# A change to a kernel

A Trainium2 kernel in Tile for eight cores. Each change is traced through the code before it is run; then its result is given, and at the end why.

## The inputs

From the reference program:

~~~python
kernel_name = 'mk_sandwich_d1_jaxref_r4_15874d'
~~~

The reference program's inputs, by name, type and shape, before any split over the cores:

~~~text
L0_attn_x: bfloat16 [4, 512, 1024]
L0_attn_w_qkv: bfloat16 [1536, 1024]
L0_attn_b_qkv: bfloat16 [1536]
L0_attn_w_o: bfloat16 [1024, 1024]
L0_attn_b_o: bfloat16 [1024]
L0_ffn_gate_w: bfloat16 [8, 1024]
L0_ffn_base_w: bfloat16 [1024, 1024]
L0_ffn_base_b: bfloat16 [1024]
L0_ffn_lora_A: bfloat16 [8, 16, 1024]
L0_ffn_lora_B: bfloat16 [8, 1024, 16]
~~~

## The kernel

This version passes the check below. Parts that the changes do not touch are left out, as marked.

~~~python
import math
from contextlib import ExitStack
import ml_dtypes
import numpy as np
import concourse.bass as bass
import concourse.tile as tile
from concourse import mybir
from concourse.kernels.custom_comms.operand import DstId, remote_transfer
from concourse.libnrt import (
    PhysicalAddress,
    get_dma_mask_from_physical,
    logical_to_physical_core_id,
)
BF = mybir.dt.bfloat16
F32 = mybir.dt.float32
ACT = mybir.ActivationFunctionType
ALU = mybir.AluOpType
AX = mybir.AxisListType
GROUPS = [list(range(8))]
EPS = 1e-5
def input_shard_spec():
    return {
        "L0_attn_x": (("core_a", "core_b"), None, None),
        "L0_attn_w_o": (("core_a", "core_b", "hbm"), None),
        "L0_ffn_base_w": (("core_a", "core_b", "hbm"), None),
        "L0_ffn_lora_A": (("core_a", "core_b", "hbm"), None, None),
        "L0_ffn_lora_B": (None, ("core_a", "core_b", "hbm"), None),
    }
# ... lines 29 to 47 left out
C_ID, C_PERM, C_ONE, C_COS, C_SIN, C_BLK, C_END = np.cumsum(
    [0, 128, 128, 128, 512, 512, 4]
).tolist()
SAFE = 63.0
def kernel(tc, ins, outs):
# ... lines 53 to 60 left out
    scale = 1.0 / math.sqrt(32.0)
    of = out.rearrange("b s d -> (b s) d")
# ... lines 63 to 72 left out
    ):
        ea = early.enter_context(tc.sbuf_pool(name="ea", bufs=1))
        wk = early.enter_context(tc.sbuf_pool(name="wk", bufs=2))
        nc.scalar.preload_act_table_set("natural_log_exp_and_others")
        xs = ea.tile([128, 4, 1024], BF, name="xs")
        ct = sb.tile([128, C_END], BF, name="ct")
        wq = ea.tile([128, 6, 1024], BF, name="wq")
        wor = ea.tile([128, 1024], BF, name="wor")
        wbs = ea.tile([128, 1024], BF, name="wbs")
        las = ea.tile([16, 1024], BF, name="las")
        lbs = ea.tile([128, 8, 16], BF, name="lbs")
        gws = ea.tile([8, 1024], BF, name="gws")
        brq = ea.tile([1, 768], BF, name="brq")
        brow = ea.tile([1, 512], BF, name="brow")
        brows = sb.tile([128, 2, 1024], BF, name="brows")
        xo = sb.tile([128, 2, 1024], BF, name="xo")
        def load_x(t, eng):
            eng.dma_start(out=xs[:, t, :], in_=x[0, t * 128 : (t + 1) * 128, :])
        def load_q(g):
            rows = w_qkv[bass.ds(hs_sp * 512, 512), :]
            nc.sync.dma_start(
                out=wq[:, g, :],
                in_=rows.rearrange("(j g d) i -> g j d i", j=4, g=4)[g],
            )
        epst = sb.tile([128, 1], F32, name="epst")
        warm = ea.tile([128, 512], BF, name="warm")
        nc.gpsimd.memset(warm[:], 1.0)
        nc.gpsimd.memset(epst[:], EPS)
        minus = sb.tile([128, 128], BF, name="minus")
        nc.gpsimd.memset(minus[:], -1.0)
        load_x(0, nc.sync)
        load_x(1, nc.scalar)
        nc.scalar.dma_start(out=ct[:, 0:C_COS], in_=ctab[:, 0:C_COS])
        load_x(2, nc.sync)
        load_x(3, nc.scalar)
        for i in range(2):
            nc.sync.dma_start(
                out=wq[:, 4 + i, :],
                in_=w_qkv[bass.ds(hs_sp * 128 + 1024 + 256 * i, 128), :],
            )
        load_q(0)
        nc.sync.dma_start(out=ct[:, C_COS:], in_=ctab[:, C_COS:C_END])
        for g in range(1, 4):
            load_q(g)
        nc.sync.dma_start(out=wor[:], in_=w_o[:, :])
        nc.sync.dma_start(out=wbs[:], in_=base_w[:, :])
        nc.sync.dma_start(
            out=xo[:],
            in_=x[0, bass.ds(hs_sp * 256, 256), :].rearrange("(t p) d -> p t d", t=2),
        )
# ... lines 123 to 132 left out
        nc.gpsimd.dma_start(out=lbs[:], in_=lora_B[:, :, :].rearrange("e o r -> o e r"))
        for i, b in enumerate((b_o, base_b)):
            nc.gpsimd.dma_start(
                out=brows[:, i, :], in_=b[:].unsqueeze(0).to_broadcast([128, 1024])
            )
        ident = ct[:, C_ID : C_ID + 128]
        pack_o = ea.tile([128, 1024], BF, name="pack_o")
        pack_f = ea.tile([128, 1280], BF, name="pack_f")
        ag_o = sb.tile([128, 8, 1024], BF, name="ag_o")
        ag_f = sb.tile([128, 8, 1280], BF, name="ag_f")
        xa = sb.tile([128, 4, 256], BF, name="xa")
        gath = [sb.tile([128, 7, 512], BF, name=f"gath{t}") for t in range(4)]
        cc = es.enter_context(
            tc.collective(
                replica_groups=GROUPS,
                shared_outs=[ag_o[:], ag_f[:]]
                + [xa[:]]
                + [a[:] for a in gath],
                sems=7,
            )
        )
        s_ago, s_agf = cc.sems[0:2]
        s_xa, s_out = cc.sems[2], cc.sems[3:7]
        def mm(o, l, r, start=True, stop=True):
            nc.tensor.matmul(o, l, r, start=start, stop=stop, skip_group_check=True)
        def rsqrt(var, scl, name):
            rs = wk.tile([128, 2], F32, name="rs_" + name)
            nc.scalar.activation(
                out=rs[:, 0:1], in_=var, func=ACT.Ln, bias=epst[:], scale=scl
            )
            nc.scalar.activation(
                out=rs[:, 1:2], in_=rs[:, 0:1], func=ACT.Exp, scale=-0.5
            )
            return rs[:, 1:2]
        def ln_stats(halves, name):
            st = wk.tile([128, 2, 6], F32, name="st_" + name)
            for i, h in enumerate(halves):
                nc.vector.bn_stats(out=st[:, i, :], in_=h)
            mv = wk.tile([128, 2], F32, name="mv_" + name)
            nc.vector.bn_aggr(out=mv[:], in_=st[:].rearrange("p a b -> p (a b)"))
            return mv[:, 0:1], rsqrt(mv[:, 1:2], 1.0, name)
        kz = [ea.tile([128, 512], BF, name=f"kz{j}") for j in range(4)]
        wos = ea.tile([128, 2, 4, 128], BF, name="wos")
        iota = sb.tile([128, 8], F32, name="iota")
        xT = ea.tile([128, 8, 512], BF, name="xT")
        wqT = [ea.tile([128, 8, 128], BF, name=f"wqT{i}") for i in range(6)]
        vs = ea.tile([128, 4, 4, 33], BF, name="vs")
        bcol = sb.tile([128, 6], F32, name="bcol")
        qk = [ea.tile([128, 512], BF, name=f"qk{g}") for g in range(4)]
        sq = [ea.tile([128, 512], BF, name=f"sq{g}") for g in range(5)]
        cosT, sinT = ct[:, C_COS : C_COS + 512], ct[:, C_SIN : C_SIN + 512]
        def evac(eng, dst, src):
            if eng == "act":
                nc.scalar.copy(out=dst, in_=src)
            else:
                nc.vector.tensor_copy(out=dst, in_=src)
        def turn(src, dst, eng, tag="t"):
            pt = ps.tile(
                [128, 8, 128], BF, name="pt", tag=tag, bufs=2 if tag == "t" else 1
            )
            for kt in range(8):
                nc.tensor.transpose(pt[:, kt, :], src(kt), ident)
            evac(eng, dst, pt[:])
        def turn_q(i, eng, tag="t"):
            turn(lambda kt: wq[:, i, kt * 128 : (kt + 1) * 128], wqT[i][:], eng, tag)
        xl, mr = {}, {}
        def stats1(t):
            mr[t] = ln_stats([xs[:, t, 0:512], xs[:, t, 512:1024]], "ln1")
        def norm1(t):
            xl[t] = wk.tile([128, 1024], BF, name="xl")
            nc.vector.tensor_scalar(
                out=xl[t][:], in0=xs[:, t, :], scalar1=mr[t][0], scalar2=mr[t][1],
                op0=ALU.subtract, op1=ALU.mult,
            )
        def turn_x(t, eng):
            turn(
                lambda kt: xl[t][:, kt * 128 : (kt + 1) * 128],
                xT[:, :, t * 128 : (t + 1) * 128], eng,
            )
        def proj_mm(pq, g, h, first):
            hs = slice(h * 256, (h + 1) * 256)
            for kt in range(8):
                mm(pq[:, hs], wqT[g][:, kt, :], xT[:, kt, hs], first and kt == 0, kt == 7)
        def rope_in(pq, g, eng):
            qb = wk.tile([128, 512], BF, name="qb", bufs=3)
            if eng == "act":
                nc.scalar.activation(
                    out=qb[:], in_=pq, func=ACT.Identity, bias=bcol[:, g : g + 1]
                )
            else:
                nc.vector.tensor_scalar(
                    out=qb[:], in0=pq, scalar1=bcol[:, g : g + 1], scalar2=None,
                    op0=ALU.add,
                )
            return qb
        def rope_turn(qb):
            pr = ps.tile([128, 512], F32, name="pr", tag="t")
            mm(pr[:], ct[:, C_PERM : C_PERM + 128], qb[:])
            return pr
        def rope_cos(qb, eng):
            t1 = wk.tile([128, 512], BF, name="t1", bufs=3)
            eng.tensor_mul(out=t1[:], in0=qb[:], in1=cosT)
            return t1
        def rope_sin(pr):
            t2 = wk.tile([128, 512], BF, name="t2", bufs=3)
            nc.vector.tensor_mul(out=t2[:], in0=pr[:], in1=sinT)
            return t2
        def rope_sum(g, t1, t2, js=None):
            if g < 4:
                nc.vector.tensor_add(out=qk[g][:], in0=t1[:], in1=t2[:])
                return
            for j in js:
                r = slice(32 * j, 32 * j + 32)
                nc.vector.tensor_add(out=kz[j][r, :], in0=t1[r, :], in1=t2[r, :])
        def square(g, qb):
            nc.gpsimd.tensor_mul(out=sq[g][:], in0=qb[:], in1=qb[:])
        def big():
            return ps.tile([128, 2, 512], F32, name="pqb", tag="big")[:, 0, :]
        with tc.manual_schedule(
            engines={
# ... lines 253 to 255 left out
        ):
            hs_pe = nc.tensor.partition_id() % 2
            wz = ps.tile([128, 512], F32, name="wz", tag="t")
            for i in range(9):
                mm(wz[:], warm[:, 0:128], warm[:])
            for j in range(4):
                nc.gpsimd.memset(kz[j][:], 0.0)
            nc.gpsimd.memset(vs[:, :, :, 32], 1.0)
            nc.gpsimd.iota(
                iota[:], pattern=[[1, 8]], base=0, channel_multiplier=0,
                allow_small_or_imprecise_dtypes=True,
            )
            nc.gpsimd.tensor_copy(
# ... lines 269 to 271 left out
            def idle(n):
                wz = ps.tile([128, 512], F32, name="wz", tag="t")
                for i in range(n):
                    mm(wz[:], warm[:, 0:128], warm[:])
            stats1(0)
            stats1(1)
# ... lines 278 to 289 left out
            pb = ps.tile([128, 6], F32, name="pb", tag="t")
            one1 = ct[0:1, C_ONE : C_ONE + 1]
            for g in range(4):
                mm(pb[:, g : g + 1], brow[:, g * 128 : (g + 1) * 128], one1)
            for i in range(2):
                mm(pb[:, 4 + i : 5 + i], brq[:, 512 + 128 * i : 640 + 128 * i], one1)
            pqk, pq0 = big(), big()
            nc.vector.tensor_copy(out=bcol[:], in_=pb[:])
            proj_mm(pqk, 4, 0, True)
            turn_q(0, "act", "o1")
            proj_mm(pqk, 4, 1, False)
            qbk = rope_in(pqk, 4, "act")
            t1k = rope_cos(qbk, nc.gpsimd)
            proj_mm(pq0, 0, 0, True)
            proj_mm(pq0, 0, 1, False)
            prk = rope_turn(qbk)
            qb0 = rope_in(pq0, 0, "act")
# ... lines 307 to 311 left out
            t2q = rope_sin(prq)
            rope_sum(0, t1q, t2q)
            rope_sum(4, t1k, t2k, (2, 3))
            square(4, qbk)
            square(0, qb0)
            turn_q(1, "act", "o1")
            turn_q(2, "act")
            turn_q(3, "act")
        def project(g, n):
            pq = ps.tile([128, 512], F32, name="pq", tag="t")
            for kt in range(8):
                mm(pq[:], wqT[g][:, kt, :], xT[:, kt, :], kt == 0, kt == 7)
                if kt % n == n - 1 and kt < 7:
                    yield
            qb = rope_in(pq[:], g, "dve")
            square(g, qb)
            t1 = rope_cos(qb, nc.vector)
            yield
            yield
            rope_sum(g, t1, rope_sin(rope_turn(qb)))
        wbc = ea.tile([128, 1024], BF, name="wbc")
        def centre():
            st = wk.tile([128, 2, 6], F32, name="st_b")
            for i in range(2):
                nc.vector.bn_stats(out=st[:, i, :], in_=wbs[:, i * 512 : (i + 1) * 512])
            mv = wk.tile([128, 2], F32, name="mv_b")
            nc.vector.bn_aggr(out=mv[:], in_=st[:].rearrange("p a b -> p (a b)"))
            nc.vector.tensor_scalar(
                out=wbc[:], in0=wbs[:], scalar1=mv[:, 0:1], scalar2=None,
                op0=ALU.subtract,
            )
        def packs():
            for a in range(2):
                nc.gpsimd.tensor_copy(
                    out=wos[:, a, :, :].rearrange("p g (j d) -> p g j d", j=4),
                    in_=wor[:, a * 512 : (a + 1) * 512].rearrange(
                        "p (j g d) -> p g j d", j=4, g=4
                    ),
                )
            turn(
                lambda i: wos[:, i // 4, i % 4, :],
                pack_o[:].rearrange("p (a b) -> p a b", a=8), "dve",
            )
            cc.remote_dma_broadcast_einops(
                ag_o[:], pack_o[:], remote_sem=s_ago, repeat="R p f -> S p R f"
            )
            yield
            turn(
                lambda kt: wbc[:, kt * 128 : (kt + 1) * 128],
                pack_f[:, 0:1024].rearrange("p (a b) -> p a b", a=8), "dve",
            )
            yield
            pt = ps.tile([128, 8, 128], BF, name="pt", tag="t")
            for kt in range(8):
                nc.tensor.transpose(
                    pt[:, 0, kt * 16 : (kt + 1) * 16],
                    las[:, kt * 128 : (kt + 1) * 128], ident[0:16, 0:16],
                )
                nc.tensor.transpose(
                    pt[:, 2, kt * 8 : (kt + 1) * 8],
                    gws[:, kt * 128 : (kt + 1) * 128], ident[0:8, 0:8],
                )
            nc.tensor.transpose(pt[:, 1, :], lbs[:].rearrange("p e r -> p (e r)"), ident)
            nc.vector.tensor_copy(
                out=pack_f[:, 1024:1280], in_=pt[:, 0:2, :].rearrange("p a b -> p (a b)")
            )
            nc.vector.tensor_copy(
                out=gT[:].rearrange("p a b -> p (a b)"), in_=pt[:, 2, 0:64]
            )
            cc.remote_dma_broadcast_einops(
                ag_f[:], pack_f[:], remote_sem=s_agf, repeat="R p f -> S p R f"
            )
            cc.wait_inc(s_ago, 16, acquire=[ag_o[:]])
            cc.wait_inc(s_agf, 16, acquire=[ag_f[:]])
        gT = sb.tile([128, 8, 8], BF, name="gT")
        aT = ea.tile([128, 2, 4, 256], BF, name="aT")
        def row_max(q, mT, mpad, cs):
            m32 = wk.tile([128, 4, 4], F32, name="m32", bufs=1)
            for qt in range(4):
                w = (qt + 1) * 128
                for j in range(4):
                    s = ps.tile([128, 512], F32, name="s", tag="t")
                    mm(s[:, 0:w], q[:, qt * 128 : w], kz[j][:, 0:w])
                    junk = wk.tile([128, 512], BF, name="junk", bufs=1)
# ... lines 396 to 404 left out
            pm = ps.tile([128, 512], BF, name="pm", tag="t")
# ... lines 406 to 410 left out
        def scores(q, kt, jp, mT=None, cs=None):
            q0 = kt * 128
            w = 512 - q0
            pT = wk.tile([128, 2, 512], BF, name="pT", bufs=6)
            if mT is None:
                st = ps.tile([128, 2, 512], F32, name="st", tag="big")
            for jj in range(2):
                j = jp * 2 + jj
                if mT is not None:
                    s1 = ps.tile([128, 512], F32, name="s1", tag="t")
                    mm(s1[:, 0:w], kz[j][:, q0 : q0 + 128], q[:, q0:512], True, False)
                    mm(
                        s1[:, 0:w], cs[:, 512 + 128 * j : 640 + 128 * j],
                        mT[:, q0:512], False, True,
                    )
                    nc.scalar.activation(
                        out=pT[:, jj, 0:w], in_=s1[:, 0:w], func=ACT.Exp, scale=scale
                    )
                else:
                    mm(st[:, jj, 0:w], kz[j][:, q0 : q0 + 128], q[:, q0:512])
            if mT is None:
                nc.scalar.activation(
                    out=pT[:, :, 0:w], in_=st[:, :, 0:w], func=ACT.Exp, scale=scale
                )
            nc.gpsimd.affine_select(
                out=pT[:, :, 0:128], in_=pT[:, :, 0:128], pattern=[[0, 2], [1, 128]],
                compare_op=ALU.is_ge, fill=0.0, base=0, channel_multiplier=-1,
            )
            return pT
        def new_po():
            po = [ps.tile([128, 512], F32, name="po", tag=f"o{h}", bufs=1) for h in range(2)]
            return [t[:, 0:264].rearrange("p (t j e) -> p t j e", t=2, j=4) for t in po]
        def weigh(po, kt, jp, pT):
            for jj in range(2):
                j = jp * 2 + jj
                for qt in range(kt, 4):
                    mm(
                        po[qt // 2][:, qt % 2, j, 0:33],
                        pT[:, jj, (qt - kt) * 128 : (qt - kt + 1) * 128],
                        vs[:, kt, j, :],
                        kt == 0 and j == 0 and qt % 2 == 0, kt == qt,
                    )
        def normalise(po, h):
            rz = wk.tile([128, 2, 4], F32, name="rz")
            am = wk.tile([128, 2, 4, 32], BF, name="am")
            nc.vector.reciprocal(out=rz[:], in_=po[h][:, :, :, 32])
            nc.vector.tensor_mul(
                out=am[:], in0=po[h][:, :, :, 0:32],
                in1=rz[:].unsqueeze(3).to_broadcast([128, 2, 4, 32]),
            )
            return am
        def flip(dst, am):
            pa = ps.tile([128, 2, 128], BF, name="pa", tag="t")
            for i in range(2):
                nc.tensor.transpose(
                    pa[:, i, :], am[:, i, :, :].rearrange("p j d -> p (j d)"), ident
                )
            nc.vector.tensor_scalar(
                out=dst, in0=pa[:].rearrange("p a b -> p (a b)"),
                scalar1=bcol[:, 5:6], scalar2=None, op0=ALU.add,
            )
        def check_norms():
            pn = ps.tile([128, 5, 4, 4], F32, name="pn", tag="t")
# ... lines 474 to 480 left out
            n2 = sb.tile([128, 2], BF, name="n2")
# ... lines 482 to 490 left out
            pn2 = ps.tile([1, 2, 128], BF, name="pn2", tag="t")
            for i in range(2):
                nc.tensor.transpose(pn2[:, i, :], n2[:, i : i + 1], ident)
            nm = sb.tile([1, 2], F32, name="nm")
            nc.vector.tensor_reduce(out=nm[:], in_=pn2[:], axis=AX.X, op=ALU.max)
            bound = sb.tile([1, 1], F32, name="bound")
# ... lines 497 to 501 left out
        flag = sb.tile([1, 1], mybir.dt.int32, name="flag")
        def halves(tag):
            if tag == "o":
                return [
                    ps.tile([128, 512], F32, name="pbo", tag=f"o{n}", bufs=1)[:]
                    for n in range(2)
                ]
            b = ps.tile([128, 2, 512], F32, name="pbig", tag=tag)
            return [b[:, n, :] for n in range(2)]
        def wo_bias(py):
            for n in range(2):
                mm(py[n], ident, brows[:, 0, n * 512 : (n + 1) * 512], True, False)
        def wo_part(py, lhs, half, g, last):
            for n in range(2):
                mm(
                    py[n].rearrange("p (r o) -> p r o", r=4), lhs,
                    ag_o[:, 4 * n : 4 * n + 4, bass.ds((half * 4 + g) * 128, 128)],
                    False, last,
                )
        def wo_own(py, t, g):
            wo_part(
                py,
                aT[:, bass.ds(hs_pe, 1), g, t * 128 : (t + 1) * 128].rearrange(
                    "p a b -> p (a b)"
                ),
                hs_pe, g, False,
            )
        def wo_other(py, t, g):
            wo_part(py, xa[:, g, t * 128 : (t + 1) * 128], 1 - hs_pe, g, g == 3)
        steps = [(g, kt, jp) for g in range(4) for kt in range(4) for jp in range(2)]
        def chain(*gens):
            for g in gens:
                yield from g
                yield
# ... lines 536 to 540 left out
        ):
            pTs, pos, flips = {}, {}, []
            def step_scores(i):
                g, kt, jp = steps[i]
                return scores(qk[g][:], kt, jp)
            centre()
            for i in (0, 1):
                pTs[i] = step_scores(i)
            pv = ps.tile([128, 4, 128], F32, name="pv", tag="o0", bufs=1)
            for t in range(4):
                for kt in range(8):
                    mm(
                        pv[:, t, :], xT[:, kt, t * 128 : (t + 1) * 128],
                        wqT[5][:, kt, :], t == 0 and kt == 0, kt == 7,
                    )
            nc.vector.tensor_copy(
                out=vs[:, :, :, 0:32], in_=pv[:].rearrange("p t (j d) -> p t j d", j=4)
            )
            def weigh_step(i):
                g, kt, jp = steps[i]
                if g not in pos:
                    pos[g] = new_po()
                weigh(pos[g], kt, jp, pTs.pop(i))
                if jp == 1 and kt % 2:
                    flips.append((i + 3, aT[:, kt // 2, g, :], normalise(pos[g], kt // 2)))
            for i in range(len(steps)):
                if i + 2 < len(steps):
                    pTs[i + 2] = step_scores(i + 2)
                if i:
                    weigh_step(i - 1)
                next(extra, None)
                while flips and flips[0][0] <= i:
                    flip(*flips.pop(0)[1:])
            for _ in extra:
                pass
            py0 = halves("big")
            wo_bias(py0)
            wo_own(py0, 0, 0)
            unsafe = nc.values_load(flag[:], min_val=0, max_val=1)
            weigh_step(len(steps) - 1)
            early_g = (0, 1)
            for g in early_g[1:]:
                wo_own(py0, 0, g)
            for f in flips:
                flip(*f[1:])
        with tc.If(unsafe > 0):
            cs = ea.tile([128, 1024], BF, name="cs")
            nc.sync.dma_start(out=cs[:], in_=ctab[:, C_END:])
            mT = ea.tile([128, 512], BF, name="mT")
            mpad = ea.tile([128, 4, 128], BF, name="mpad")
            nc.gpsimd.memset(mpad[:], 0.0)
            qg = ea.tile([128, 512], BF, name="qg")
            ag = ea.tile([128, 2, 256], BF, name="ag")
            qa = ea.tile([128, 4, 512], BF, name="qa")
            for g in range(4):
                nc.vector.tensor_copy(out=qa[:, g, :], in_=qk[g][:])
            with tc.For_i(0, 4, 1) as g:
# ... lines 598 to 610 left out
                )
            wo_bias(py0)
            for g in early_g:
                wo_own(py0, 0, g)
        for arm in tc.SwitchCoreId([mybir.EngineType.Pool], n=128):
            rank = arm.logical % 8
            base = arm.logical - rank
            dst = logical_to_physical_core_id(
                base + (rank ^ 1), arm.node_id_4, trn_type="TRN2"
            )
            pa = PhysicalAddress.from_phys(dst)
            free = get_dma_mask_from_physical(arm.pa.phys, dst)
            engines = [e for e in range(16) if free >> e & 1]
            cc.remote_dma_fused(
                [
                    remote_transfer(
                        dst_ids=[DstId(rid=pa.rid, pnc=pa.pnc)],
                        dma_engine_mask=sum(1 << e for e in engines[8 * i : 8 * i + 8]),
                        remote_sem=s_xa.sem,
                        src=aT[:, ~rank & 1, 2 * i : 2 * i + 2, :].rearrange(
                            "p a b -> p (a b)"
                        ),
                        dst=xa[:, 2 * i : 2 * i + 2, :].rearrange("p a b -> p (a b)"),
                    )
                    for i in range(2)
                ]
            )
        cc.wait_inc(s_xa, 16, acquire=[xa[:]])
        def store(ob, t, n):
            for arm in tc.SwitchCoreId(
                [mybir.EngineType.Pool, mybir.EngineType.SP], n=128
            ):
                rank = arm.logical % 8
                if rank:
                    dst = logical_to_physical_core_id(
                        arm.logical - rank, arm.node_id_4, trn_type="TRN2"
                    )
                    pa = PhysicalAddress.from_phys(dst)
                    cc.remote_dma_fused(
                        [
                            remote_transfer(
                                dst_ids=[DstId(rid=pa.rid, pnc=pa.pnc)],
                                dma_engine_mask=get_dma_mask_from_physical(
                                    arm.pa.phys, dst
                                ),
                                remote_sem=s_out[2 * t + n].sem,
                                src=ob,
                                dst=gath[2 * t + n][:, rank - 1, :],
                            )
                        ]
                    )
                else:
                    senders = (
                        logical_to_physical_core_id(
                            arm.logical + r, arm.node_id_4, trn_type="TRN2"
                        )
                        for r in range(1, 8)
                    )
                    cc.wait_inc(
                        s_out[2 * t + n],
                        sum(
                            bin(get_dma_mask_from_physical(p, arm.pa.phys)).count("1")
                            for p in senders
                        ),
                        acquire=[gath[2 * t + n][:]],
                    )
                    nc.sync.dma_start(out=of[t * 128 : (t + 1) * 128, n * 512 : (n + 1) * 512], in_=ob)
                    nc.sync.dma_start(
                        out=of[256:, n * 512 : (n + 1) * 512].rearrange("(r t p) d -> t p r d", r=7, t=2)[t],
                        in_=gath[2 * t + n][:],
                    )
        pys = [py0, None]
        c = [{}, {}]
        def rstd_of(var, bias, name):
            rs = wk.tile([128, 2], F32, name="rs_" + name)
            nc.scalar.activation(out=rs[:, 0:1], in_=var, func=ACT.Ln, bias=bias)
            nc.scalar.activation(
                out=rs[:, 1:2], in_=rs[:, 0:1], func=ACT.Exp, scale=-0.5
            )
            return rs
        def stats(parts, name):
            st = wk.tile([128, 2, 6], F32, name="st_" + name)
            for i, h in enumerate(parts):
                nc.vector.bn_stats(out=st[:, i, :], in_=h)
            mv = wk.tile([128, 2], F32, name="mv_" + name)
            nc.vector.bn_aggr(out=mv[:], in_=st[:].rearrange("p a b -> p (a b)"))
            return mv
        def stats_y(t):
            c[t]["mv1"] = stats(pys[t], "lny")
            c[t]["rs1"] = rstd_of(c[t]["mv1"][:, 1:2], epst[:], "lny")
        def residual(t):
            x1 = c[t]["x1"] = wk.tile([128, 1024], BF, name="x1")
            for n in range(2):
                ns = slice(n * 512, (n + 1) * 512)
                nc.vector.scalar_tensor_tensor(
                    out=x1[:, ns], in0=pys[t][n], scalar=c[t]["rs1"][:, 1:2],
                    in1=xo[:, t, ns], op0=ALU.mult, op1=ALU.add,
                )
        def turn_x1(t):
            x2T = c[t]["x2T"] = [
                wk.tile([128, 4, 128], BF, name=f"x2T{n}") for n in range(2)
            ]
            for n in range(2):
                pt = ps.tile([128, 4, 128], BF, name="pt", tag="t")
                for i in range(4):
                    kt = 4 * n + i
                    nc.tensor.transpose(
                        pt[:, i, :], c[t]["x1"][:, kt * 128 : (kt + 1) * 128], ident
                    )
                nc.scalar.copy(out=x2T[n][:], in_=pt[:])
        def x2(t, kt):
            return c[t]["x2T"][kt // 4][:, kt % 4, :]
        def small_mm(t):
            pl = c[t]["pl"] = ps.tile([128, 136], F32, name="pl", tag=f"o{t}", bufs=1)
            for kt in range(8):
                mm(pl[:, 128:136], x2(t, kt), gT[:, kt, :], kt == 0, kt == 7)
                mm(
                    pl[:, 0:128].rearrange("p (e r) -> p e r", e=8), x2(t, kt),
                    ag_f[:, :, 1024 + kt * 16 : 1024 + kt * 16 + 16], False, kt == 7,
                )
        def stats_x(t):
            x1 = c[t]["x1"]
            mv = c[t]["mv2"] = stats([x1[:, 0:512], x1[:, 512:1024]], "ln2")
            rs = c[t]["rs2"] = rstd_of(mv[:, 1:2], epst[:], "ln2")
            sd = wk.tile([128, 1], F32, name="sd")
            nc.scalar.activation(out=sd[:], in_=rs[:, 0:1], func=ACT.Exp, scale=0.5)
            dg = c[t]["dg"] = wk.tile([128, 128], BF, name="dg")
            nc.scalar.mul(out=dg[:], in_=ident, mul=sd[:])
            e2 = c[t]["e2"] = wk.tile([128, 1], F32, name="e2")
            nc.vector.tensor_scalar(
                out=e2[:], in0=mv[:, 1:2], scalar1=EPS, scalar2=EPS,
                op0=ALU.add, op1=ALU.mult,
            )
            ps1 = c[t]["ps1"] = wk.tile([128, 1], F32, name="ps1")
            nc.vector.tensor_scalar(
                out=ps1[:], in0=c[t]["mv1"][:, 0:1], scalar1=c[t]["rs1"][:, 1:2],
                scalar2=-1.0, op0=ALU.mult, op1=ALU.mult,
            )
        def route(t):
            pc = wk.tile([128, 136], F32, name="pc")
            nc.vector.scalar_tensor_tensor(
                out=pc[:], in0=nsum[:], scalar=c[t]["mv2"][:, 0:1], in1=c[t]["pl"][:],
                op0=ALU.mult, op1=ALU.add,
            )
            lg = pc[:, 128:136]
            mx = wk.tile([128, 8], F32, name="mx")
            nc.vector.max(out=mx[:], in_=lg)
            gsc = wk.tile([128, 4], F32, name="gsc")
            nc.vector.tensor_sub(out=gsc[:, 0:1], in0=mx[:, 1:2], in1=mx[:, 0:1])
            nc.scalar.activation(
                out=gsc[:, 1:2], in_=gsc[:, 0:1], func=ACT.Exp,
                scale=c[t]["rs2"][:, 1:2],
            )
            ix = wk.tile([128, 8], mybir.dt.uint32, name="ix")
            nc.vector.max_index(out=ix[:], in_max=mx[:], in_values=lg)
            ixf = wk.tile([128, 2], F32, name="ixf")
            nc.vector.tensor_copy(out=ixf[:], in_=ix[:, 0:2])
            nc.vector.tensor_scalar(
                out=gsc[:, 2:3], in0=gsc[:, 1:2], scalar1=0.5, scalar2=0.5,
                op0=ALU.mult, op1=ALU.add,
            )
            wf = wk.tile([128, 2, 8], F32, name="wf")
            nc.vector.tensor_scalar(
                out=wf[:, 1, :], in0=iota[:], scalar1=ixf[:, 1:2],
                scalar2=gsc[:, 1:2], op0=ALU.is_equal, op1=ALU.mult,
            )
            nc.vector.reciprocal(out=gsc[:, 3:4], in_=gsc[:, 2:3])
            nc.vector.scalar_tensor_tensor(
                out=wf[:, 0, :], in0=iota[:], scalar=ixf[:, 0:1], in1=wf[:, 1, :],
                op0=ALU.is_equal, op1=ALU.add,
            )
            hs = c[t]["hs"] = wk.tile([128, 8, 16], BF, name="hs")
            nc.vector.scalar_tensor_tensor(
                out=hs[:], in0=pc[:, 0:128].rearrange("p (e r) -> p e r", e=8),
                scalar=gsc[:, 3:4],
                in1=wf[:, 0, :].unsqueeze(2).to_broadcast([128, 8, 16]),
                op0=ALU.mult, op1=ALU.mult,
            )
        def base_mm(t, n):
            if n == 0:
                c[t]["pf"] = halves("big")
            pf = c[t]["pf"]
            o3 = pf[n].rearrange("p (r o) -> p r o", r=4)
            for kt in range(8):
                mm(
                    o3, x2(t, kt),
                    ag_f[:, 4 * n : 4 * n + 4, kt * 128 : (kt + 1) * 128], kt == 0, False,
                )
        def turn_h(t):
            ph = ps.tile([128, 128], BF, name="ph", tag=f"o{t}", bufs=1)
            nc.tensor.transpose(ph[:], c[t]["hs"][:].rearrange("p e r -> p (e r)"), ident)
            hT = c[t]["hT"] = wk.tile([128, 128], BF, name="hT")
            nc.scalar.copy(out=hT[:], in_=ph[:])
        def lora_mm(t, n):
            pf = c[t]["pf"]
            mm(pf[n], c[t]["dg"][:], brows[:, 1, n * 512 : (n + 1) * 512], False, False)
            mm(
                pf[n].rearrange("p (r o) -> p r o", r=4), c[t]["hT"][:],
                ag_f[:, 4 * n : 4 * n + 4, 1152:1280], False, True,
            )
        def finish_tile(t):
            pf, x1 = c[t]["pf"], c[t]["x1"]
            mv = stats(pf, "lnf")
            rs = rstd_of(mv[:, 1:2], c[t]["e2"][:], "lnf")
            k = wk.tile([128, 2], F32, name="k")
            nc.vector.tensor_scalar(
                out=k[:, 0:1], in0=mv[:, 0:1], scalar1=-1.0, scalar2=None, op0=ALU.mult
            )
            nc.vector.tensor_scalar(
                out=k[:, 1:2], in0=k[:, 0:1], scalar1=rs[:, 1:2],
                scalar2=c[t]["ps1"][:], op0=ALU.mult, op1=ALU.add,
            )
            on = wk.tile([128, 1024], BF, name="on")
            ob = wk.tile([128, 1024], BF, name="ob")
            for n in range(2):
                ns = slice(n * 512, (n + 1) * 512)
                nc.scalar.activation(
                    out=on[:, ns], in_=pf[n], func=ACT.Identity, bias=k[:, 1:2],
                    scale=rs[:, 1:2],
                )
                nc.vector.tensor_add(out=ob[:, ns], in0=on[:, ns], in1=x1[:, ns])
            return ob
        nsum = sb.tile([128, 136], F32, name="nsum")
        manual = {
            mybir.EngineType.PE, mybir.EngineType.Activation, mybir.EngineType.DVE,
        }
        with tc.manual_schedule(engines=manual):
            for g in (2, 3):
                wo_own(py0, 0, g)
            pn = ps.tile([128, 136], F32, name="pn", tag="t")
            for kt in range(8):
                mm(pn[:, 128:136], minus[:], gT[:, kt, :], kt == 0, kt == 7)
                mm(
                    pn[:, 0:128].rearrange("p (e r) -> p e r", e=8), minus[:],
                    ag_f[:, :, 1024 + kt * 16 : 1024 + kt * 16 + 16], False, kt == 7,
                )
            nc.vector.tensor_copy(out=nsum[:], in_=pn[:])
            py1 = pys[1] = halves("big")
            wo_bias(py1)
            for g in range(2):
                wo_own(py1, 1, g)
            for g in range(4):
                wo_other(py0, 0, g)
            for g in range(2, 4):
                wo_own(py1, 1, g)
            for g in range(4):
                wo_other(py1, 1, g)
        early.close()
        wk = late = es.enter_context(
            tc.sbuf_pool(name="late", bufs=2, reuse_waits="tile")
        )
        with tc.manual_schedule(engines=manual):
            stats_y(0)
            residual(0)
            turn_x1(0)
            small_mm(0)
            stats_y(1)
            stats_x(0)
            base_mm(0, 0)
            residual(1)
            turn_x1(1)
            base_mm(0, 1)
            route(0)
            turn_h(0)
            stats_x(1)
            for n in range(2):
                lora_mm(0, n)
            small_mm(1)
            ob = finish_tile(0)
            base_mm(1, 0)
            route(1)
            base_mm(1, 1)
            turn_h(1)
            for n in range(2):
                lora_mm(1, n)
        for n in range(2):
            store(ob[:, n * 512 : (n + 1) * 512], 0, n)
        with tc.manual_schedule(engines=manual):
            ob = finish_tile(1)
        for n in range(2):
            store(ob[:, n * 512 : (n + 1) * 512], 1, n)
~~~

## The check

Each version is built for the chip and then run in the instruction-level simulator with its race detector on. The run must end, and the outputs must be finite and agree with the reference within bounds. A version can fail by a data race, a semaphore race, a deadlock, NaN or inf, wrong values, a read of memory that it has not written, or a refusal by the build. The simulator fills memory that was never written with NaN and refuses most reads of bytes that still belong to an earlier tile. Tile gives a tile its slot at its first write; tiles of one tag take their slots in the order in which the code first writes them, while other ready work may be reordered; a deadlock over slots is found when the kernel is built. The race detector takes semaphore waits and drains, with what follows from them, as order. Queue order serves between TensorE's matmuls and transposes, except in the row-tile case below; on another engine it does not order a compute instruction's write after an earlier compute instruction's read, whatever the distance. It also counts as data races, when nothing orders them, two engines on one PSUM bank and 32-partition quadrant, reads included; two matmuls from different row tiles of one tiling mode into one bank and quadrant; and two Pool instructions in which different Q7 cores both read or both write the same 16 partitions, the cores being counted from each operand's start partition. A wait on an engine's compute instruction covers its earlier compute instructions. Most reads of SBUF or PSUM bytes last written under another tensor's name are refused, padding included.

## Change 1, to the kernel above

~~~diff
--- before.py
+++ after.py
@@ -141,18 +141,23 @@
         ag_o = sb.tile([128, 8, 1024], BF, name="ag_o")
         ag_f = sb.tile([128, 8, 1280], BF, name="ag_f")
         xa = sb.tile([128, 4, 256], BF, name="xa")
-        gath = [sb.tile([128, 7, 512], BF, name=f"gath{t}") for t in range(4)]
+        near, far = range(1, 4), range(4, 8)
+        gath = [
+            sb.tile([128, len(r), 512], BF, name=f"gath{t}_{r[0]}")
+            for t in range(4)
+            for r in (near, far)
+        ]
         cc = es.enter_context(
             tc.collective(
                 replica_groups=GROUPS,
                 shared_outs=[ag_o[:], ag_f[:]]
                 + [xa[:]]
                 + [a[:] for a in gath],
-                sems=7,
+                sems=11,
             )
         )
         s_ago, s_agf = cc.sems[0:2]
-        s_xa, s_out = cc.sems[2], cc.sems[3:7]
+        s_xa, s_out = cc.sems[2], cc.sems[3:11]
         def mm(o, l, r, start=True, stop=True):
             nc.tensor.matmul(o, l, r, start=start, stop=stop, skip_group_check=True)
         def rsqrt(var, scl, name):
@@ -246,6 +251,17 @@
                 nc.vector.tensor_add(out=kz[j][r, :], in0=t1[r, :], in1=t2[r, :])
         def square(g, qb):
             nc.gpsimd.tensor_mul(out=sq[g][:], in0=qb[:], in1=qb[:])
+        wbc = ea.tile([128, 1024], BF, name="wbc")
+        def centre():
+            st = wk.tile([128, 2, 6], F32, name="st_b")
+            for i in range(2):
+                nc.vector.bn_stats(out=st[:, i, :], in_=wbs[:, i * 512 : (i + 1) * 512])
+            mv = wk.tile([128, 2], F32, name="mv_b")
+            nc.vector.bn_aggr(out=mv[:], in_=st[:].rearrange("p a b -> p (a b)"))
+            nc.vector.tensor_scalar(
+                out=wbc[:], in0=wbs[:], scalar1=mv[:, 0:1], scalar2=None,
+                op0=ALU.subtract,
+            )
         def big():
             return ps.tile([128, 2, 512], F32, name="pqb", tag="big")[:, 0, :]
         with tc.manual_schedule(
@@ -312,6 +328,7 @@
             t2q = rope_sin(prq)
             rope_sum(0, t1q, t2q)
             rope_sum(4, t1k, t2k, (2, 3))
+            centre()
             square(4, qbk)
             square(0, qb0)
             turn_q(1, "act", "o1")
@@ -329,17 +346,6 @@
             yield
             yield
             rope_sum(g, t1, rope_sin(rope_turn(qb)))
-        wbc = ea.tile([128, 1024], BF, name="wbc")
-        def centre():
-            st = wk.tile([128, 2, 6], F32, name="st_b")
-            for i in range(2):
-                nc.vector.bn_stats(out=st[:, i, :], in_=wbs[:, i * 512 : (i + 1) * 512])
-            mv = wk.tile([128, 2], F32, name="mv_b")
-            nc.vector.bn_aggr(out=mv[:], in_=st[:].rearrange("p a b -> p (a b)"))
-            nc.vector.tensor_scalar(
-                out=wbc[:], in0=wbs[:], scalar1=mv[:, 0:1], scalar2=None,
-                op0=ALU.subtract,
-            )
         def packs():
             for a in range(2):
                 nc.gpsimd.tensor_copy(
@@ -543,7 +549,6 @@
             def step_scores(i):
                 g, kt, jp = steps[i]
                 return scores(qk[g][:], kt, jp)
-            centre()
             for i in (0, 1):
                 pTs[i] = step_scores(i)
             pv = ps.tile([128, 4, 128], F32, name="pv", tag="o0", bufs=1)
@@ -575,14 +580,13 @@
                 pass
             py0 = halves("big")
             wo_bias(py0)
+            weigh_step(len(steps) - 1)
+            early_g = (0, 1)
             wo_own(py0, 0, 0)
             unsafe = nc.values_load(flag[:], min_val=0, max_val=1)
-            weigh_step(len(steps) - 1)
-            early_g = (0, 1)
-            for g in early_g[1:]:
-                wo_own(py0, 0, g)
             for f in flips:
                 flip(*f[1:])
+            wo_own(py0, 0, 1)
         with tc.If(unsafe > 0):
             cs = ea.tile([128, 1024], BF, name="cs")
             nc.sync.dma_start(out=cs[:], in_=ctab[:, C_END:])
@@ -636,49 +640,55 @@
                 ]
             )
         cc.wait_inc(s_xa, 16, acquire=[xa[:]])
+        def lanes(phys):
+            ms = [get_dma_mask_from_physical(p, phys[0]) for p in phys]
+            tight = 0
+            for m in ms[1:]:
+                if m != 0xFFFF:
+                    tight |= m
+            return [m & ~tight if m == 0xFFFF and m & ~tight else m for m in ms]
         def store(ob, t, n):
             for arm in tc.SwitchCoreId(
                 [mybir.EngineType.Pool, mybir.EngineType.SP], n=128
             ):
                 rank = arm.logical % 8
+                phys = [
+                    logical_to_physical_core_id(
+                        arm.logical - rank + r, arm.node_id_4, trn_type="TRN2"
+                    )
+                    for r in range(8)
+                ]
+                masks = lanes(phys)
                 if rank:
-                    dst = logical_to_physical_core_id(
-                        arm.logical - rank, arm.node_id_4, trn_type="TRN2"
-                    )
-                    pa = PhysicalAddress.from_phys(dst)
+                    pa = PhysicalAddress.from_phys(phys[0])
+                    k = 4 * t + 2 * n + (rank in far)
                     cc.remote_dma_fused(
                         [
                             remote_transfer(
                                 dst_ids=[DstId(rid=pa.rid, pnc=pa.pnc)],
-                                dma_engine_mask=get_dma_mask_from_physical(
-                                    arm.pa.phys, dst
-                                ),
-                                remote_sem=s_out[2 * t + n].sem,
+                                dma_engine_mask=masks[rank],
+                                remote_sem=s_out[k].sem,
                                 src=ob,
-                                dst=gath[2 * t + n][:, rank - 1, :],
+                                dst=gath[k][:, rank - (4 if rank in far else 1), :],
                             )
                         ]
                     )
                 else:
-                    senders = (
-                        logical_to_physical_core_id(
-                            arm.logical + r, arm.node_id_4, trn_type="TRN2"
+                    ns = slice(n * 512, (n + 1) * 512)
+                    nc.sync.dma_start(out=of[t * 128 : (t + 1) * 128, ns], in_=ob)
+                    for i, rs in enumerate((near, far)):
+                        k = 4 * t + 2 * n + i
+                        cc.wait_inc(
+                            s_out[k],
+                            sum(bin(masks[r]).count("1") for r in rs),
+                            acquire=[gath[k][:]],
                         )
-                        for r in range(1, 8)
-                    )
-                    cc.wait_inc(
-                        s_out[2 * t + n],
-                        sum(
-                            bin(get_dma_mask_from_physical(p, arm.pa.phys)).count("1")
-                            for p in senders
-                        ),
-                        acquire=[gath[2 * t + n][:]],
-                    )
-                    nc.sync.dma_start(out=of[t * 128 : (t + 1) * 128, n * 512 : (n + 1) * 512], in_=ob)
-                    nc.sync.dma_start(
-                        out=of[256:, n * 512 : (n + 1) * 512].rearrange("(r t p) d -> t p r d", r=7, t=2)[t],
-                        in_=gath[2 * t + n][:],
-                    )
+                        nc.sync.dma_start(
+                            out=of[rs[0] * 256 : (rs[-1] + 1) * 256, ns].rearrange(
+                                "(r t p) d -> t p r d", t=2, p=128
+                            )[t],
+                            in_=gath[k][:],
+                        )
         pys = [py0, None]
         c = [{}, {}]
         def rstd_of(var, bias, name):
@@ -702,6 +712,11 @@
             x1 = c[t]["x1"] = wk.tile([128, 1024], BF, name="x1")
             for n in range(2):
                 ns = slice(n * 512, (n + 1) * 512)
+                if t:
+                    yb = wk.tile([128, 512], BF, name="yb")
+                    nc.scalar.mul(out=yb[:], in_=pys[t][n], mul=c[t]["rs1"][:, 1:2])
+                    nc.vector.tensor_add(out=x1[:, ns], in0=yb[:], in1=xo[:, t, ns])
+                    continue
                 nc.vector.scalar_tensor_tensor(
                     out=x1[:, ns], in0=pys[t][n], scalar=c[t]["rs1"][:, 1:2],
                     in1=xo[:, t, ns], op0=ALU.mult, op1=ALU.add,
@@ -786,12 +801,12 @@
                 in1=wf[:, 0, :].unsqueeze(2).to_broadcast([128, 8, 16]),
                 op0=ALU.mult, op1=ALU.mult,
             )
-        def base_mm(t, n):
-            if n == 0:
+        def base_mm(t, n, kts=range(8)):
+            if "pf" not in c[t]:
                 c[t]["pf"] = halves("big")
             pf = c[t]["pf"]
             o3 = pf[n].rearrange("p (r o) -> p r o", r=4)
-            for kt in range(8):
+            for kt in kts:
                 mm(
                     o3, x2(t, kt),
                     ag_f[:, 4 * n : 4 * n + 4, kt * 128 : (kt + 1) * 128], kt == 0, False,
@@ -801,18 +816,22 @@
             nc.tensor.transpose(ph[:], c[t]["hs"][:].rearrange("p e r -> p (e r)"), ident)
             hT = c[t]["hT"] = wk.tile([128, 128], BF, name="hT")
             nc.scalar.copy(out=hT[:], in_=ph[:])
-        def lora_mm(t, n):
-            pf = c[t]["pf"]
-            mm(pf[n], c[t]["dg"][:], brows[:, 1, n * 512 : (n + 1) * 512], False, False)
-            mm(
-                pf[n].rearrange("p (r o) -> p r o", r=4), c[t]["hT"][:],
-                ag_f[:, 4 * n : 4 * n + 4, 1152:1280], False, True,
-            )
-        def finish_tile(t):
-            pf, x1 = c[t]["pf"], c[t]["x1"]
-            mv = stats(pf, "lnf")
-            rs = rstd_of(mv[:, 1:2], c[t]["e2"][:], "lnf")
-            k = wk.tile([128, 2], F32, name="k")
+        def bias_mm(t):
+            for n in range(2):
+                mm(
+                    c[t]["pf"][n], c[t]["dg"][:],
+                    brows[:, 1, n * 512 : (n + 1) * 512], False, False,
+                )
+        def lora_mm(t):
+            for n in range(2):
+                mm(
+                    c[t]["pf"][n].rearrange("p (r o) -> p r o", r=4), c[t]["hT"][:],
+                    ag_f[:, 4 * n : 4 * n + 4, 1152:1280], False, True,
+                )
+        def stats_f(t):
+            mv = stats(c[t]["pf"], "lnf")
+            rs = c[t]["rsf"] = rstd_of(mv[:, 1:2], c[t]["e2"][:], "lnf")
+            k = c[t]["k"] = wk.tile([128, 2], F32, name="k")
             nc.vector.tensor_scalar(
                 out=k[:, 0:1], in0=mv[:, 0:1], scalar1=-1.0, scalar2=None, op0=ALU.mult
             )
@@ -820,15 +839,22 @@
                 out=k[:, 1:2], in0=k[:, 0:1], scalar1=rs[:, 1:2],
                 scalar2=c[t]["ps1"][:], op0=ALU.mult, op1=ALU.add,
             )
-            on = wk.tile([128, 1024], BF, name="on")
-            ob = wk.tile([128, 1024], BF, name="ob")
+        def last(t):
+            pf, x1, k, rs = (c[t][i] for i in ("pf", "x1", "k", "rsf"))
+            on = [wk.tile([128, 512], BF, name=f"on{n}") for n in range(2)]
+            ob = [wk.tile([128, 512], BF, name=f"ob{n}") for n in range(2)]
+            nc.scalar.activation(
+                out=on[0][:], in_=pf[0], func=ACT.Identity, bias=k[:, 1:2],
+                scale=rs[:, 1:2],
+            )
+            nc.vector.tensor_scalar(
+                out=on[1][:], in0=pf[1], scalar1=rs[:, 1:2], scalar2=k[:, 1:2],
+                op0=ALU.mult, op1=ALU.add,
+            )
             for n in range(2):
-                ns = slice(n * 512, (n + 1) * 512)
-                nc.scalar.activation(
-                    out=on[:, ns], in_=pf[n], func=ACT.Identity, bias=k[:, 1:2],
-                    scale=rs[:, 1:2],
-                )
-                nc.vector.tensor_add(out=ob[:, ns], in0=on[:, ns], in1=x1[:, ns])
+                nc.vector.tensor_add(
+                    out=ob[n][:], in0=on[n][:], in1=x1[:, n * 512 : (n + 1) * 512]
+                )
             return ob
         nsum = sb.tile([128, 136], F32, name="nsum")
         manual = {
@@ -847,11 +873,9 @@
             nc.vector.tensor_copy(out=nsum[:], in_=pn[:])
             py1 = pys[1] = halves("big")
             wo_bias(py1)
-            for g in range(2):
-                wo_own(py1, 1, g)
             for g in range(4):
                 wo_other(py0, 0, g)
-            for g in range(2, 4):
+            for g in range(4):
                 wo_own(py1, 1, g)
             for g in range(4):
                 wo_other(py1, 1, g)
@@ -864,28 +888,31 @@
             residual(0)
             turn_x1(0)
             small_mm(0)
+            stats_x(0)
             stats_y(1)
-            stats_x(0)
             base_mm(0, 0)
+            route(0)
+            base_mm(0, 1, range(6))
+            turn_h(0)
             residual(1)
+            base_mm(0, 1, range(6, 8))
+            bias_mm(0)
+            lora_mm(0)
             turn_x1(1)
-            base_mm(0, 1)
-            route(0)
-            turn_h(0)
             stats_x(1)
-            for n in range(2):
-                lora_mm(0, n)
             small_mm(1)
-            ob = finish_tile(0)
+            stats_f(0)
             base_mm(1, 0)
             route(1)
+            ob = last(0)
             base_mm(1, 1)
             turn_h(1)
-            for n in range(2):
-                lora_mm(1, n)
+            bias_mm(1)
+            lora_mm(1)
         for n in range(2):
-            store(ob[:, n * 512 : (n + 1) * 512], 0, n)
+            store(ob[n][:], 0, n)
         with tc.manual_schedule(engines=manual):
-            ob = finish_tile(1)
+            stats_f(1)
+            ob = last(1)
         for n in range(2):
-            store(ob[:, n * 512 : (n + 1) * 512], 1, n)
+            store(ob[n][:], 1, n)
~~~

### Trace

1. The hunks, in order.
   - `gath` becomes eight tiles (`near` 3 slots, `far` 4 slots). `sems` goes from 7 to 11 and `s_out` becomes `cc.sems[3:11]`.
   - `wbc` and `centre()` move up. The call moves into the first manual block after `rope_sum(4, ...)`.
   - `weigh_step(31)` moves before `wo_own(py0, 0, 0)`, and `wo_own(py0, 0, 1)` moves after the flips.
   - `lanes` is new. `store` uses masks, two semaphores per (t, n), and two gather stores.
   - `residual(1)` goes through `yb` on ScalarE.
   - `base_mm` takes `kts`; `lora_mm` is split into `bias_mm` and `lora_mm`; `finish_tile` is split into `stats_f` and `last`.
   - The wo order and the tail order change, and `store` receives `ob[n][:]`.

2. Gather shapes and indices. The list runs t-index 0..3 outer and (near, far) inner, so index 2·(2t+n)+i = 4t+2n+i, which is `k`. For t=0, n=0, rank 1: k=0, slot 1−1=0. Rank 3: slot 2 of 3. Rank 4: k=1, slot 0. Rank 7: slot 3 of 4. For t=1, n=1, rank 7: k=7, the last tile and the last of 8 semaphores. Bytes per partition are 4·(3+4)·1024 = 28672, equal to 4·7·1024 before. The variable `r` inside the comprehension is local. All indices are in range.

3. Output rows. Near: `of[256:1024]`, 768 rows = r 3 × t 2 × p 128. Far: `rs[0]*256`=1024 to (7+1)·256=2048, r = 4. Indexing `[t]` leaves p r d, matching `gath[k]` as [128, r, 512]. Own rows are t·128. All 2048 rows are covered, each once per n.

4. Masks. `lanes(phys)` computes masks toward `phys[0]`. `ms[0]` is the mask from core 0 to itself; it is computed but used by neither arm. Could that call raise? Its behaviour for an equal pair is not printed; nothing shown says it refuses. `tight` is the union of non-full masks among ranks 1 to 7. A full mask becomes `m & ~tight` unless that is empty. Each result is a subset of the original and nonzero if the original was. Sender and receiver run the same function over the same group: `arm.logical - rank + r`. The sender's increments equal its mask's bit count if each engine gives one, which is the accounting the replaced wait also used, so near waits for ranks 1-3 and far for 4-7.
   Does a narrowed mask with, say, 12 or 8 engines divide the transfer? The earlier `s_xa` transfer already takes `engines[8*i:8*i+8]`, with 16 as the total, so 8 works; another count would depend on the unseen splitter. Non-full masks existed in the old code. Could it be 0xFFFF & ~tight with an awkward count such as 14? 128 partitions over that is not settled by the lines.

5. Semaphore meeting: each `s_out[k]` is waited on once, at its full total, by core 0 alone. Near and far each have their own semaphore, so one set cannot satisfy the other's wait. Total semaphores 11 are requested and `cc.sems[3:11]` gives 8.

6. `centre()` moves. It reads `wbs`, loaded by `nc.sync.dma_start(out=wbs[:], ...)` before the block, and writes `wbc`, read by `packs()` later. `wbc` is a Python closure name defined before `packs`. In `ea`, `st_b` and `mv_b` are tagged by own names with two slots, first used here as before. DVE order in the manual block waits on `wbs`'s DMA; that DMA is issued on SP with no dependence on the block. No cycle.

7. `py0` order. `halves("big")` takes a big slot; `wo_bias` opens both banks with start. Now `weigh_step(31)` runs before `wo_own(py0,0,0)`. `weigh_step(31)` is g=3, kt=3, jp=1: it pops `pTs[31]`, writes `pos[3]`, normalises half 1 and appends a flip. `wo_own(py0, 0, 0)` reads `aT[..., 0, 0:128]`, written by the flips for g=0, which ran in the loop. `wo_own(py0,0,1)` reads g=1, flipped long before. It also reads `ag_o`, whose wait comes at the end of `packs()`, run through in the loop over `steps` before this. `unsafe` is still read within the block. `early_g` is still defined for the `If`, which rebuilds `wo_bias` then both `wo_own`; the printed order does not matter there.

8. wo order in the later block. `py1 = halves("big")` is followed by `wo_bias(py1)`, then `wo_other(py0, 0, g)` with last at g==3, then `wo_own(py1,1,g)` for all four, then `wo_other(py1)`. Each group has one start in `wo_bias` and the banks differ. `xa` is acquired before. Sums are unchanged.

9. "big" slots. The tag is [128, 2, 512] F32 = two banks. The pool's bufs line is omitted, but `py0` is still in use when `wo_bias(py1)` writes `py1`, which shows two live at once, so with o0, o1 and "t" at 2 the banks come to 4+2+2=8. The tail writes, in order: py0, py1, pf(0), pf(1). pf(0) at `base_mm(0,0)` needs py0 released: readers are `stats_y(0)` and `residual(0)`, both earlier. pf(1) at `base_mm(1,0)` needs py1 released: readers `stats_y(1)` and `residual(1)`, both placed before. pf(0) is last read in `last(0)`, which needs no later slot. No cycle on PE/ACT/DVE.

10. Tags o0, o1. `small_mm(0)` pl on o0, then `turn_h(0)` ph on o0 after `route(0)` reads pl. `small_mm(1)` pl on o1, then ph after `route(1)`. Order in the code: route(0), base_mm(0,1,0..5), turn_h(0): fine. `base_mm(0,1,range(6,8))` continues kt 6, 7 with start False. `turn_h(0)` transposes into another bank between, which leaves pf's bits alone.

11. Accumulation with `base_mm(0, 1, range(6))`: start at kt==0 on bank n=1; `"pf" not in c[t]` allocates once, at `base_mm(0,0)`. `bias_mm(0)` needs `dg` from `stats_x(0)`, earlier. `lora_mm(0)` needs hT from `turn_h(0)`. Correct, and the same for t=1, where `stats_x(1)` precedes.

12. Two-buffer `wk` tags in the late pool, which is where trouble could sit. Names st_*/mv_* have tag per name: lny, ln2, lnf each used twice, so both fit. `rs_lny`, `rs_ln2`, `rs_lnf` likewise. `k`, `sd`, `dg`, `e2`, `ps1`, `x1`, `hs`, `hT`: once per t. `x2T0`, `x2T1`, `pc`, `gsc` too. `yb` is made twice in residual(1), for n=0 and 1. `on0`, `on1`, `ob0`, `ob1` are two per name across t. Is `c[t]["k"]` clobbered by route's local names? Keys there are "hs" and "mv2" only. Nothing rotates out while live.

13. Tag "t" in the tail: `turn_x1` alone uses it, two per t; each is evacuated by ScalarE copy at once.

14. Engine orders. `residual(1)`: `nc.scalar.mul(out=yb, in_=pys[1][n], mul=rs1[:,1:2])`, a per-partition scalar as `nc.scalar.mul(out=dg, mul=sd)` already uses. `rs1` for t=1 comes from `stats_y(1)`, earlier. ACT order: turn_h(0)'s copy hT precedes residual(1)'s muls. turn_h(0) needs route(0), placed before on DVE; route(0) needs `nsum` and `rs2`. PE order: turn_h(0), base_mm(0,1,6..7), bias, lora, then turn_x1(1) needing x1(1). No back edge.

15. PSUM bank sharing in `last`: ScalarE reads `pf[0]` and VectorE reads `pf[1]`. These are `b[:, 0, :]` and `b[:, 1, :]`, 2 KiB each, so separate banks. Does stats_f(0)'s bn_stats on both banks overlap ScalarE's read? `on[0]` needs `k`, which follows bn_stats on DVE. Does PE write pf(0) then? Finished at lora_mm. The Trainium skill's PSUM page makes the bank and quadrant the unit of collision, and that is kept apart here.

16. `last(1)` operands: `tensor_scalar` takes two [P,1] F32 scalars and one PSUM input, legal. `ob[n]` is read remotely by `store`; ob0/ob1 for t=1 go to the second slots, so the sends of t=0 are not overwritten.

17. Space: `late` gains `yb` (2 × 1 KiB); on/ob totals are unchanged (2 × 4 KiB). It opens after `early.close()`, so growth is small.

18. SP and Pool orders in `store`. The core-0 arm issues its own store, waits near, stores near, waits far, stores far. Peers never wait on core 0's part of `store`, so no cycle. Do `ns` and `rs` shadow anything outer? They are local to `store`.

19. Weighing. The riskiest new access is core 0's read of `gath[k]`, closed by `cc.wait_inc(s_out[k], sum(bin(masks[r]).count("1") for r in rs), acquire=[gath[k][:]])` with masks both sides derive alike. What stays open is the helper's handling of narrowed masks and of the self pair. No printed line fails; the forecast is a pass.

Verdict before the run: it passes the check (chance of passing: 77 in 100).

### Result

The version passed the check.

## Why change 1 passed

A near version deadlocked:

~~~text
concourse.bass_interp.DeadlockException: Deadlock detected!
Tile gath0_158 (needed by I-166, InstRemoteDMABroadcastHostgenTriggerAnt from kernel.py::150) is waiting for a slot of tag 'gath0' (without tag= or offset=, a tile's tag is its name) of pool 'sb' (bufs=1); all of that tag's slots are held by gath0_157.
Tile gath1_160 (needed by I-166, InstRemoteDMABroadcastHostgenTriggerAnt from kernel.py::150) is waiting for a slot of tag 'gath1' (without tag= or offset=, a tile's tag is its name) of pool 'sb' (bufs=1); all of that tag's slots are held by gath1_159.
[cut]
~~~

From that version to this one:

~~~diff
--- before.py
+++ after.py
@@ -144,5 +144,5 @@
         near, far = range(1, 4), range(4, 8)
         gath = [
-            sb.tile([128, len(r), 512], BF, name=f"gath{t}")
+            sb.tile([128, len(r), 512], BF, name=f"gath{t}_{r[0]}")
             for t in range(4)
             for r in (near, far)
~~~

The weakest place is the slot of each gather tile. All eight come from `sb`, whose `bufs=1` the near version's message gives, and all are passed together by `[a[:] for a in gath]` in `shared_outs`. The message states the rule: without `tag=` or `offset=`, a tile's tag is its name, and tiles of one tag share that tag's slots.

The list comprehension makes a near and a far tile for each `t`. With `name=f"gath{t}"` the two share tag `gath0` (then `gath1`, and so on), which has one slot. The message shows it: `gath0_158` waits while `gath0_157` holds the slot, and `gath1_160` likewise behind `gath1_159`. Both waiting tiles are needed by I-166, a broadcast trigger that the message places at line 150, the line `cc = es.enter_context(` that opens the collective. The holder `gath0_157` is in the `shared_outs` of the same call, and its last reader is the gather `nc.sync.dma_start` near the end of the kernel, which waits on a semaphore of this collective. Its slot therefore cannot be freed before I-166 runs, and I-166 cannot run before it is freed. The message is cut after the two waits.

`name=f"gath{t}_{r[0]}"` gives `gath0_1` and `gath0_4` and so on: eight tags, eight slots. Total bytes are as before, 4·(3+4)·1024 = 28672 per partition. The kernel before the change had four tiles with four names, so no tag was shared.

On a chip. No chip run of this version is shown, and a pass in the simulator leaves that open.

The trace in hindsight. The trace reached the pass without testing the place that mattered. Steps 2 to 5 closed the indices, rows and counts of the split gather buffers, and steps 6 and 12 used names as tags for the `wk` tiles only. No step asked whether the eight tiles of `gath` have eight names. Two details are false, and neither changes the verdict. Step 6 puts `st_b` and `mv_b` in `ea`, but both come from `wk`, which is the pool with two slots per tag. Step 12 says that the keys in `route` are `hs` and `mv2` only, but it also reads `pl` and `rs2`; it does not touch `k`, so the conclusion stands. Step 4 left the narrowed masks and the self pair open; the run settles that the build accepts them and that the counts agree in the simulator. Step 9 inferred the slots of `big` from two live tiles, since the pool's line is left out.

To carry over. When one live buffer is split into several in a pool with `bufs=1`, check that each tile gets its own name or tag, above all when all of them are handed to one collective.
